# A change to a kernel

A Trainium2 kernel in raw Bass. Each change is traced through the code before it is run; then its result is given, and at the end why.

## The inputs

From the reference program:

~~~python
kernel_name = 'mk_conv_preact_d2_conv_nhwc1024_r4_ba72b6'
~~~

The reference program's inputs, by name, type and shape:

~~~text
x: float32 [8, 16, 16, 256]
L0_conv_w_qkv0: float32 [256, 768]
L0_conv_w_out0: float32 [256, 256]
L0_conv_w_qkv1: float32 [256, 768]
L0_conv_w_out1: float32 [256, 256]
L1_conv_Wq: float32 [256, 256]
L1_conv_bq: float32 [256]
L1_conv_Wk: float32 [256, 256]
L1_conv_bk: float32 [256]
L1_conv_Wv: float32 [256, 256]
L1_conv_bv: float32 [256]
L1_conv_Wo: float32 [256, 256]
L1_conv_bo: float32 [256]
L1_conv_sigma: float32 [1]
~~~

## The kernel

This version passes the check below. Parts that the changes do not touch are left out, as marked.

~~~python
import concourse.bass as bass
from concourse import mybir
from contextlib import ExitStack
FP32 = mybir.dt.float32
FP32R = mybir.dt.float32r
INT32 = mybir.dt.int32
ALU = mybir.AluOpType
ACT = mybir.ActivationFunctionType
AX = mybir.AxisListType
BATCHES, SIDE, DIM = 8, 16, 256
TOKENS = SIDE * SIDE
P = 128
TT = TOKENS // P
CC = DIM // P
HEAD = 16
GROUP = 8
EPS = 1e-5
QUAD = 32
QUADS = P // QUAD
ACT_KV = 3
TILES = 2 * TT
PAIR = 32
PAIRS = P // PAIR
FOUR = 2 * PAIR
HALVES = P // FOUR
SEQS = P // SIDE
NEAR = SEQS // HALVES
FAR = 1.0e30
def tile_of(n):
    return 1 - n // TT, n % TT
def build(nc, x, w_qkv0, w_out0, w_qkv1, w_out1, wq, bq, wk, bk, wv, bv, wo, bo, sigma, out):
    with ExitStack() as ctx:
        def sb(name, shape, dt=FP32):
            return ctx.enter_context(nc.sbuf_tensor(name, shape, dt))
        def sem(name):
            return ctx.enter_context(nc.semaphore(name))
# ... lines 37 to 71 left out
        row_mask = sb("row_mask", [P, P])
        col_mask = sb("col_mask", [P, TT, TOKENS])
# ... lines 74 to 91 left out
        k_v = sb("k_v", [P, 2, TT, 2, DIM])
# ... lines 93 to 105 left out
        row_term = sb("row_term", [P, TT])
        log_row = sb("log_row", [P, TT, P])
        log_col = sb("log_col", [P, TT, TOKENS])
# ... lines 109 to 118 left out
        bank = [ctx.enter_context(nc.psum_tensor(f"bank{i}", [P, 512], FP32)) for i in range(8)]
        trans_bank, stat_bank = bank[0], bank[1]
        kv_bank = bank[2:4]
        qkv_bank = bank[4:6]
        ot_bank = bank[2:4]
        y_bank, t_bank = bank[6], bank[6]
        proj_bank, q_bank = [bank[0], bank[2], bank[4], bank[5]], [bank[7], bank[4]]
        norm_bank, final_s_bank = [bank[0], bank[6]], bank[2]
        vp_bank, at_bank, pv_bank = bank[7], bank[7], bank[7]
        x_loaded, stored = sem("x_loaded"), sem("stored")
        w_loaded = [sem(f"w_loaded{i}") for i in range(2)]
        wout_loaded, l1_loaded, bias_loaded = sem("wout_loaded"), sem("l1_loaded"), sem("bias_loaded")
        iota_done, const_step, consts_ready = sem("iota_done"), sem("const_step"), sem("consts_ready")
# ... lines 132 to 140 left out
        rstd_ready = [sem(f"rstd_ready{k}") for k in range(2)]
        coef_ready = [sem(f"coef_ready{k}") for k in range(2)]
        xn_ready = [sem(f"xn_ready{k}") for k in range(2)]
        xn_hi_done = [sem(f"xn_hi_done{k}") for k in range(2)]
        xn_split = [sem(f"xn_split{k}") for k in range(2)]
        res_loaded, turned = sem("res_loaded"), sem("turned")
        kv_proj, kv_act, kv_dve = sem("kv_proj"), sem("kv_act"), sem("kv_dve")
        v_cleared, v_placed = sem("v_cleared"), [sem(f"v_placed{axis}") for axis in range(2)]
        q_proj, q_taken = sem("q_proj"), sem("q_taken")
        pe_waited = sem("pe_waited")
        kv_ready, o_ready = sem("kv_ready"), sem("o_ready")
        kv_masked, kv_masked_act = sem("kv_masked"), sem("kv_masked_act")
        o_even_done, o_done, ot_ready = sem("o_even_done"), sem("o_done"), sem("ot_ready")
# ... lines 154 to 158 left out
        s_ready, logits_done, max_ready = sem("s_ready"), sem("logits_done"), sem("max_ready")
# ... lines 160 to 162 left out
        pv_ready, out_ready = sem("pv_ready"), sem("out_ready")
        x_dram = x.rearrange("b h w d -> b (h w) d")
        out_dram = out.rearrange("b h w d -> b (h w) d")
        def by_axis(ap, axis):
            return ap.rearrange("p (h w) -> p w h", h=SIDE) if axis == 0 else ap.rearrange("p (h w) -> p h w", h=SIDE)
        block = ctx.enter_context(nc.Block())
        @block.sync
        def _(sp):
# ... lines 171 to 173 left out
            def load_residual(b):
                sp.dma_start(x_res[:, :, :], x_dram[bass.ds(b, 1), :, :].rearrange("a (t p) d -> p (a t) d", p=P)
                             ).then_inc(res_loaded, 16)
            def store_y(b):
                sp.wait_ge(out_ready, b + 1)
                sp.dma_start(out_dram[bass.ds(b, 1), :, :].rearrange("a (t p) d -> p (a t) d", p=P), y_out[:, :, :]
                             ).then_inc(stored, 16)
            load_x(0)
            sp.dma_start(wqkv_in[:, 1, :, :], w_qkv1.rearrange("(c p) n -> p c n", p=P)).then_inc(w_loaded[1], 16)
            for i, w in enumerate((wq, wk)):
                sp.dma_start(wl1[:, i, :, :], w.rearrange("(c p) n -> p c n", p=P)).then_inc(l1_loaded, 16)
            for i, w in enumerate((w_out0, w_out1)):
                sp.dma_start(wout_in[:, i, :, :], w.rearrange("(c p) n -> p c n", p=P)).then_inc(wout_loaded, 16)
            for i, vector in enumerate((bq, bk, bv)):
                sp.dma_start(bias_in[:, i, :], vector.rearrange("(c p) -> p c", p=P), allow_slow_non_contiguous=True).then_inc(bias_loaded, 16)
            sp.dma_start(sig[:, :], sigma.rearrange("(a n) -> a n", a=1).partition_broadcast(P)).then_inc(bias_loaded, 16)
            load_residual(0)
            sp.dma_start(bo_row[:, :], bo.rearrange("(a n) -> a n", a=1).partition_broadcast(P)).then_inc(bias_loaded, 16)
            def place_v(b, axis):
                if axis == 1:
                    sp.wait_ge(kv_act, ACT_KV * b + TT)
                else:
                    sp.wait_ge(kv_dve, b + 1)
                for s in range(SEQS):
                    tokens = slice(s * SIDE, (s + 1) * SIDE)
                    sp.dma_start(v_wide[tokens, axis, :, s % NEAR, :], k_v[tokens, axis, :, 1, :]).then_inc(v_placed[axis], 16)
            def next_x(b):
                sp.wait_ge(xt_ready[0], b)
                load_x(b)
            def next_residual(b):
                sp.wait_ge(x1_ready, b)
                load_residual(b)
            def batch(b, has_prev, next_batches):
                if next_batches >= 2:
                    next_x(b + 2)
# ... lines 209 to 214 left out
            next_x(1)
            sp.wait_ge(v_cleared, 1)
            place_v(0, 1)
            place_v(0, 0)
# ... lines 219 to 223 left out
            store_y(BATCHES - 1)
            sp.wait_ge(stored, 16 * BATCHES)
        @block.gpsimd
        def _(pool):
# ... lines 228 to 247 left out
            turn(0)
            def batch(b, has_prev, has_next):
                if has_next:
                    inverse_root(0, b + 1)
# ... lines 252 to 255 left out
                pool.wait_ge(x1_ready, b + 1)
                pool.wait_ge(out_ready, b)
                for t in range(TT):
                    last = pool.tensor_tensor(x1b[:, t, :], x1[:, t, :], bias_out[:, :], ALU.add)
# ... lines 260 to 276 left out
        def _(act):
# ... lines 278 to 280 left out
            def normalise(k, b):
                act.wait_ge(coef_ready[k], b + 1)
                act.wait_ge(xn_split[k], b)
                if k == 0:
                    act.wait_ge(turned, b)
                for c in range(CC):
                    last = act.activation(xn[k][:, c, :], norm_bank[k][:, c * TOKENS:(c + 1) * TOKENS], ACT.Identity,
                                          bias=nbias[k][:, c:c + 1], scale=rstd[k][:, c:c + 1])
                last.then_inc(xn_ready[k], 1)
            def take_kv(b, i):
                axis, t = tile_of(i)
                src = proj_bank[i]
                act.wait_ge(kv_proj, TILES * b + i + 1)
                act.activation(k_v[:, axis, t, :, :].rearrange("p i d -> p (i d)"), src[:, :], ACT.Copy).then_inc(kv_act, 1)
            def take_q(b, i):
                act.wait_ge(q_proj, 2 * b + i + 1)
                act.activation(q[:, 1 - i, :, :].rearrange("p c n -> p (c n)"), q_bank[i][:, :], ACT.Copy).then_inc(q_taken, 1)
            def mask_kv(b, axis):
                act.wait_ge(kv_ready, 2 * b + 2 - axis)
                for head in range(FOUR // HEAD):
                    own = slice(head % 2 * HEAD, (head % 2 + 1) * HEAD)
                    last = act.activation(kv[axis][:, 1, :, :, :, head // 2, own].rearrange("p t c s e -> p (t c s) e"),
                                          kv_bank[1][:, :].rearrange("p (a e) -> p a e", e=PAIR)[:, :, own], ACT.Copy,
                                          scale=head_scale[:, head:head + 1])
                last.then_inc(kv_masked_act, 1)
            def take_even(b, axis):
                act.wait_ge(o_ready, 2 * b + 2 - axis)
                for r in range(HALVES):
                    src = qkv_bank[r][:, :].rearrange("p (m s a) -> p m s a", m=TT * CC, s=2)
                    act.activation(o_even[:, r, :, :], src[:, :, 0, :], ACT.Copy, scale=parity[:, 0:1]).then_inc(o_even_done, 1)
            def split_o(b, axis):
                act.wait_ge(ot_ready, 2 * b + 2 - axis)
                for c in range(CC):
                    last = act.activation(by_axis(o_hi[:, axis, c, :], axis),
                                          ot_bank[1 - axis][:, c * TOKENS:(c + 1) * TOKENS].rearrange("p (s i) -> p s i", s=SIDE), ACT.Copy)
                last.then_inc(o_hi_done, 1)
            def exponentials(b, t):
                act.wait_ge(max_ready, b + 1)
                act.activation(exp_row[:, t, :], log_row[:, t, :], ACT.Exp, bias=neg_max[:, 0, t:t + 1],
                               accum_out=exp_sum[:, 0, t:t + 1])
                act.activation(exp_col[:, t, :], log_col[:, t, :], ACT.Exp, bias=neg_max[:, 1, t:t + 1],
                               accum_out=exp_sum[:, 1, t:t + 1]).then_inc(exp_done, 1)
            def split_attn(b):
                act.wait_ge(at_ready, b + 1)
                act.activation(at_hi[:, :, :, :].rearrange("p j i q -> p (j i q)"), at_bank[:, :], ACT.Copy).then_inc(at_hi_done, 1)
            def high_t(b):
                act.wait_ge(t_ready, b + 1)
                for c in range(CC):
                    last = act.activation(t_hi[:, c, :], t_bank[:, c * TOKENS:(c + 1) * TOKENS], ACT.Identity, bias=c1[:, c:c + 1])
                last.then_inc(t_hi_done, 1)
            def high_values(b):
                act.wait_ge(vp_ready, b + 1)
                act.activation(vp_hi[:, :, :].rearrange("p t d -> p (t d)"), vp_bank[:, :], ACT.Copy).then_inc(vp_hi_done, 1)
            def attention(b, has_prev, has_next):
                mask_kv(b, 1)
                if has_prev:
                    high_t(b - 1)
                    high_values(b - 1)
                take_even(b, 1)
                mask_kv(b, 0)
                if has_next:
                    normalise(0, b + 1)
                take_even(b, 0)
                split_o(b, 1)
                if has_prev:
                    exponentials(b - 1, 0)
                if has_next:
                    take_kv(b + 1, 0)
                    take_q(b + 1, 0)
                if has_prev:
                    exponentials(b - 1, 1)
                split_o(b, 0)
                if has_next:
                    take_kv(b + 1, 1)
                    take_kv(b + 1, 2)
            def project(b, has_prev, has_next):
                if has_prev:
                    split_attn(b - 1)
                normalise(1, b)
                if has_next:
                    take_q(b + 1, 1)
            def high_qkv(axis):
                act.wait_ge(w_loaded[axis], 16)
                act.activation(wqkv_hi[:, axis, :, 0:DIM], wqkv_in[:, axis, :, 0:DIM], ACT.Copy, scale=DIM ** -0.5)
                act.activation(wqkv_hi[:, axis, :, DIM:3 * DIM], wqkv_in[:, axis, :, DIM:3 * DIM], ACT.Copy).then_inc(w_hi_done, 1)
            act.wait_ge(const_step, 1)
            act.activation(head_f[:, :], head_i[:, :], ACT.Copy).then_inc(head_ready, 1)
            high_qkv(1)
            high_qkv(0)
# ... lines 370 to 372 left out
            act.activation(wout_hi[:, :, :, :].rearrange("p a c n -> p (a c n)"),
                           wout_in[:, :, :, :].rearrange("p a c n -> p (a c n)"), ACT.Copy).then_inc(w_hi_done, 1)
            def high_fold(dst, step):
                act.wait_ge(fold_ready, step)
                act.activation(dst[:, :, :].rearrange("p c n -> p (c n)"), y_bank[:, :], ACT.Copy).then_inc(fold_hi_done, 1)
            high_fold(g_hi, 1)
            for i in range(ACT_KV):
                take_kv(0, i)
            take_q(0, 0)
            take_q(0, 1)
            high_fold(wvo_hi, 3)
            attention(0, False, True)
            project(0, False, True)
            with act.Fori(1, BATCHES - 1) as b:
                attention(b, True, True)
                project(b, True, True)
            attention(BATCHES - 1, True, False)
            project(BATCHES - 1, True, False)
            high_t(BATCHES - 1)
            high_values(BATCHES - 1)
# ... lines 393 to 396 left out
        def _(dve):
            steps = [0]
            def const(inst):
                inst.then_inc(const_step, 1)
                steps[0] += 1
                dve.wait_ge(const_step, steps[0])
# ... lines 403 to 413 left out
            def statistics(k, b):
                dve.wait_ge(xt_ready[k], b + 1)
                for c in range(CC):
                    last = dve.bn_stats(moments[k][:, c, :], norm_bank[k][:, c * TOKENS:(c + 1) * TOKENS])
                last.then_inc(norm_step[k], 1)
                dve.wait_ge(norm_step[k], 4 * b + 1)
                dve.memset(gate[:, :], 0.0)
                for c in range(CC):
                    last = dve.bn_aggr(mv[k][:, c, :], moments[k][:, c, :])
                last.then_inc(stat_in[k], 1)
            def spread(k, b):
                dve.wait_ge(stat_sum[k], 2 * b + 1)
                dve.tensor_copy(gmean[k][:, :], stat_bank[:, 0:CC]).then_inc(norm_step[k], 1)
                dve.wait_ge(norm_step[k], 4 * b + 2)
                dve.tensor_tensor(shift[k][:, 0, :], mv[k][:, :, 0], gmean[k][:, :], ALU.subtract).then_inc(norm_step[k], 1)
                dve.wait_ge(norm_step[k], 4 * b + 3)
                dve.tensor_tensor(shift[k][:, 1, :], shift[k][:, 0, :], shift[k][:, 0, :], ALU.mult).then_inc(norm_step[k], 1)
                dve.wait_ge(norm_step[k], 4 * b + 4)
                dve.tensor_tensor(shift[k][:, 0, :], shift[k][:, 1, :], mv[k][:, :, 1], ALU.add).then_inc(stat_in[k], 1)
            def variance(k, b):
                dve.wait_ge(stat_sum[k], 2 * b + 2)
                dve.tensor_scalar(var_eps[k][:, :], stat_bank[:, CC:2 * CC], EPS, None, ALU.add).then_inc(var_ready[k], 1)
            def coefficients(k, b):
                dve.wait_ge(rstd_ready[k], b + 1)
                dve.scalar_tensor_tensor(nbias[k][:, :], gmean[k][:, :], -1.0, rstd[k][:, :], ALU.mult, ALU.mult).then_inc(coef_ready[k], 1)
            def split_xn(k, b):
                dve.wait_ge(xn_ready[k], b + 1)
                dve.tensor_copy(xn_hi[k][:, :, :], xn[k][:, :, :]).then_inc(xn_hi_done[k], 1)
                dve.wait_ge(xn_hi_done[k], b + 1)
                dve.tensor_tensor(xn_lo[k][:, :, :], xn[k][:, :, :], xn_hi[k][:, :, :].bitcast(FP32), ALU.subtract).then_inc(xn_split[k], 1)
            def take_kv(b, i):
                axis, t = tile_of(i)
                src = proj_bank[i]
                dve.wait_ge(kv_act, ACT_KV * (b + 1))
                dve.wait_ge(kv_proj, TILES * b + i + 1)
                dve.tensor_copy(k_v[:, axis, t, :, :].rearrange("p i d -> p (i d)"), src[:, :]).then_inc(kv_dve, 1)
            def mask_kv(b, axis):
                dve.wait_ge(kv_ready, 2 * b + 2 - axis)
                for pair in range(2):
                    last = dve.tensor_tensor(kv[axis][:, 0, :, :, :, pair, :].rearrange("p t c s e -> p (t c s) e"),
                                             kv_bank[0][:, :].rearrange("p (a e) -> p a e", e=PAIR),
                                             block_mask[:, pair * PAIR:(pair + 1) * PAIR].unsqueeze(1).broadcast_to([P, TT * CC * NEAR, PAIR]),
                                             ALU.mult)
                last.then_inc(kv_masked, 1)
            def take_odd(b, axis):
                for r in range(HALVES):
                    dve.wait_ge(o_even_done, 4 * b + 2 * (1 - axis) + r + 1)
                    src = qkv_bank[r][:, :].rearrange("p (m s a) -> p m s a", m=TT * CC, s=2)
                    last = dve.scalar_tensor_tensor(
                        o_tok[:, axis, :, :].rearrange("p t (c h a) -> p (t c) h a", c=CC, h=HALVES)[:, :, r, :],
                        src[:, :, 1, :], parity[:, 1:2], o_even[:, r, :, :], ALU.mult, ALU.add)
                last.then_inc(o_done, 1)
            def split_o(b, axis):
                dve.wait_ge(o_hi_done, 2 * b + 2 - axis)
                for c in range(CC):
                    last = dve.tensor_tensor(by_axis(o_lo[:, axis, c, :], axis),
                                             ot_bank[1 - axis][:, c * TOKENS:(c + 1) * TOKENS].rearrange("p (s i) -> p s i", s=SIDE),
                                             by_axis(o_hi[:, axis, c, :].bitcast(FP32), axis), ALU.subtract)
                last.then_inc(o_lo_done, 1)
            def logits(b, s_bank):
                dve.wait_ge(row_done, b + 1)
                dve.wait_ge(s_ready, TT * (b + 1))
                for t in range(TT):
                    dve.scalar_tensor_tensor(log_row[:, t, :], s_bank[:, t * TOKENS + t * P:t * TOKENS + (t + 1) * P],
                                             row_term[:, t:t + 1], row_mask[:, :], ALU.add, ALU.add)
                    last = dve.scalar_tensor_tensor(log_col[:, t, :], s_bank[:, t * TOKENS:(t + 1) * TOKENS],
                                                    row_term[:, t:t + 1], col_mask[:, t, :], ALU.add, ALU.add)
                last.then_inc(logits_done, 1)
            def maxima(b):
                dve.wait_ge(logits_done, b + 1)
                dve.tensor_reduce(neg_max[:, 0, :], log_row[:, :, :], AX.X, ALU.max, negate=True)
                dve.tensor_reduce(neg_max[:, 1, :], log_col[:, :, :], AX.X, ALU.max, negate=True).then_inc(max_ready, 1)
            def split_attn(b):
                dve.wait_ge(at_hi_done, b + 1)
                dve.tensor_tensor(at_lo[:, :, :, :].rearrange("p j i q -> p (j i q)"), at_bank[:, :],
                                  at_hi[:, :, :, :].rearrange("p j i q -> p (j i q)").bitcast(FP32), ALU.subtract).then_inc(at_lo_done, 1)
            def final_sum(b):
                dve.wait_ge(pv_ready, TT * (b + 1))
                dve.wait_ge(x1b_ready, b + 1)
                dve.wait_ge(stored, 16 * b)
                dve.tensor_tensor(y_out[:, :, :].rearrange("p t d -> p (t d)"), pv_bank[:, :],
                                  x1b[:, :, :].rearrange("p t d -> p (t d)"), ALU.add).then_inc(out_ready, 1)
            def invert_sums(b):
                dve.wait_ge(exp_done, TT * (b + 1))
                dve.reciprocal(inv_sum[:, :, :], exp_sum[:, :, :]).then_inc(sums_inverted, 1)
# ... lines 499 to 508 left out
            def low_t(b):
                dve.wait_ge(t_hi_done, b + 1)
                for c in range(CC):
                    last = dve.scalar_tensor_tensor(t_lo[:, c, :], t_bank[:, c * TOKENS:(c + 1) * TOKENS], c1[:, c:c + 1],
                                                    t_hi[:, c, :].bitcast(FP32), ALU.add, ALU.subtract)
                last.then_inc(t_lo_done, 1)
            def take_row_term(b):
                dve.wait_ge(row_ready, b + 1)
                dve.tensor_scalar(row_term[:, :], stat_bank[:, 2 * CC:2 * CC + TT], s0[:, :], None, ALU.add).then_inc(row_done, 1)
            def low_values(b):
                dve.wait_ge(vp_hi_done, b + 1)
                dve.tensor_tensor(vp_lo[:, :, :].rearrange("p t d -> p (t d)"), vp_bank[:, :],
                                  vp_hi[:, :, :].rearrange("p t d -> p (t d)").bitcast(FP32), ALU.subtract).then_inc(vp_lo_done, 1)
            def attention(b, has_prev, has_next):
                if has_next:
                    statistics(0, b + 1)
                mask_kv(b, 1)
                if has_prev:
                    take_row_term(b - 1)
                if has_next:
                    spread(0, b + 1)
                if has_prev:
                    low_t(b - 1)
                    low_values(b - 1)
                take_odd(b, 1)
                if has_next:
                    variance(0, b + 1)
                mask_kv(b, 0)
                if has_next:
                    coefficients(0, b + 1)
                if has_prev:
                    logits(b - 1, y_bank)
                if has_next:
                    split_xn(0, b + 1)
                take_odd(b, 0)
                split_o(b, 1)
                if has_prev:
                    maxima(b - 1)
                split_o(b, 0)
            def project(b, has_prev, has_next):
                if has_prev:
                    invert_sums(b - 1)
                dve.wait_ge(y_ready, b + 1)
                dve.wait_ge(res_loaded, 16 * (b + 1))
                dve.wait_ge(x1b_ready, b)
                dve.tensor_tensor(x1[:, :, :].rearrange("p t d -> p (t d)"), y_bank[:, :],
                                  x_res[:, :, :].rearrange("p t d -> p (t d)"), ALU.add).then_inc(x1_ready, 1)
                statistics(1, b)
                if has_prev:
                    split_attn(b - 1)
                if has_next:
                    take_kv(b + 1, 3)
                spread(1, b)
                variance(1, b)
                coefficients(1, b)
                if has_prev:
                    final_sum(b - 1)
                split_xn(1, b)
            def low_qkv(axis):
                dve.wait_ge(w_hi_done, 2 - axis)
                dve.scalar_tensor_tensor(wqkv_lo[:, axis, :, 0:DIM], wqkv_in[:, axis, :, 0:DIM], DIM ** -0.5,
                                         wqkv_hi[:, axis, :, 0:DIM].bitcast(FP32), ALU.mult, ALU.subtract)
                dve.tensor_tensor(wqkv_lo[:, axis, :, DIM:3 * DIM], wqkv_in[:, axis, :, DIM:3 * DIM],
                                  wqkv_hi[:, axis, :, DIM:3 * DIM].bitcast(FP32), ALU.subtract).then_inc(w_split, 1)
# ... lines 573 to 580 left out
            const(dve.tensor_copy(parity[:, 1:2], par_i[:, :]))
            dve.tensor_scalar(parity[:, 0:1], parity[:, 1:2], -1.0, 1.0, ALU.mult, ALU.add).then_inc(consts_ready, 1)
            low_qkv(1)
            coefficients(0, 0)
# ... lines 585 to 591 left out
            def low_fold(lo, hi, step):
                dve.wait_ge(fold_hi_done, step)
                dve.tensor_tensor(lo[:, :, :].rearrange("p c n -> p (c n)"), y_bank[:, :],
                                  hi[:, :, :].rearrange("p c n -> p (c n)").bitcast(FP32), ALU.subtract).then_inc(fold_split, 1)
# ... lines 596 to 606 left out
            for t in range(TT):
                last = dve.tensor_scalar(hcol[:, t:t + 1], pi[:, 1:2], float(t * SIDE // TT), None, ALU.add)
            const(last)
            masks = [(row_mask[:, :], P, 2, pi[:, 2:3], 1, pi[:, 1:2])]
            masks += [(col_mask[:, t, :], TOKENS, 1, hcol[:, t:t + 1], 2, pi[:, 2:3]) for t in range(TT)]
            for i, (mask, width, along, mine, across, same) in enumerate(masks):
                if i == 1:
                    take_kv(0, 3)
                inside, dist = scratch[:, 0, 0:width], scratch[:, 1, 0:width]
                dve.tensor_scalar(dist, ji[:, along, 0:width], mine, None, ALU.subtract)
                const(dve.tensor_scalar(inside, ji[:, across, 0:width], same, None, ALU.is_equal))
                const(dve.tensor_tensor(dist, dist, inside, ALU.mult))
                const(dve.tensor_tensor(dist, dist, dist, ALU.mult))
                dve.tensor_scalar(inside, inside, -1.0, FAR, ALU.add, ALU.mult)
                const(dve.tensor_scalar(dist, dist, neg_gw[:, :], None, ALU.mult))
                const(dve.tensor_tensor(mask, dist, inside, ALU.add))
            dve.wait_ge(fold_ready, 2)
            dve.tensor_copy(r_col[:, :], stat_bank[:, 8:8 + CC])
            dve.tensor_copy(c1[:, :], stat_bank[:, 10:10 + CC]).then_inc(bias_step, 1)
            dve.tensor_copy(s0[:, :], stat_bank[:, 12:13]).then_inc(bias_step, 1)
            dve.tensor_tensor(bias_out[:, :], kv_bank[0][:, 0:DIM], bo_row[:, :], ALU.add).then_inc(bias_step, 1)
            low_fold(wvo_lo, wvo_hi, 2)
            attention(0, False, True)
            project(0, False, True)
            with dve.Fori(1, BATCHES - 1) as b:
                attention(b, True, True)
                project(b, True, True)
            attention(BATCHES - 1, True, False)
            project(BATCHES - 1, True, False)
            take_row_term(BATCHES - 1)
            low_t(BATCHES - 1)
            logits(BATCHES - 1, final_s_bank)
            maxima(BATCHES - 1)
            low_values(BATCHES - 1)
            invert_sums(BATCHES - 1)
            last_weights()
            split_attn(BATCHES - 1)
            final_sum(BATCHES - 1)
        @block.tensor
        def _(pe):
            def product(dst, pairs, first=True, final=True):
                passes = [(a, b) for (a_hi, a_lo), (b_hi, b_lo) in pairs
                          for a, b in ((a_hi, b_hi), (a_hi, b_lo), (a_lo, b_hi))]
                for i, (a, b) in enumerate(passes):
                    last = pe.matmul(dst, a, b, start=(first and i == 0), stop=(final and i == len(passes) - 1))
                return last
            def transpose_tokens(src, dst):
                for c in range(CC):
                    for t in range(TT):
                        last = pe.transpose(dst[:, c * TOKENS + t * P:c * TOKENS + (t + 1) * P],
                                            src[:, t, c * P:(c + 1) * P], ident[:, :])
                return last
            def group_mean(k, b):
                pe.wait_ge(stat_in[k], 2 * b + 1)
                pe.matmul(stat_bank[:, 0:CC], group_avg[:, :], mv[k][:, :, 0], start=True, stop=True).then_inc(stat_sum[k], 1)
            def group_variance(k, b):
                pe.wait_ge(stat_in[k], 2 * b + 2)
                pe.matmul(stat_bank[:, CC:2 * CC], group_avg[:, :], shift[k][:, 0, :], start=True, stop=True).then_inc(stat_sum[k], 1)
            def project_kv(b, i):
                axis, t = tile_of(i)
                if i == 0:
                    pe.wait_ge(xn_split[0], b + 1)
                if i == TT:
                    pe.wait_ge(turned, b + 1)
                hi, lo = (xt_hi, xt_lo) if axis == 0 else (xn_hi[0], xn_lo[0])
                product(proj_bank[i][:, :],
                        [((hi[:, c, t * P:(t + 1) * P], lo[:, c, t * P:(t + 1) * P]),
                          (wqkv_hi[:, axis, c, DIM:3 * DIM], wqkv_lo[:, axis, c, DIM:3 * DIM])) for c in range(CC)]
                        ).then_inc(kv_proj, 1)
            def project_q(b, i):
                axis = 1 - i
                hi, lo = (xt_hi, xt_lo) if axis == 0 else (xn_hi[0], xn_lo[0])
                if i == 1:
                    pe.wait_ge(kv_act, ACT_KV * (b + 1))
                for m in range(CC):
                    last = product(q_bank[i][:, m * TOKENS:(m + 1) * TOKENS],
                                   [((wqkv_hi[:, axis, c, m * P:(m + 1) * P], wqkv_lo[:, axis, c, m * P:(m + 1) * P]),
                                     (hi[:, c, :], lo[:, c, :])) for c in range(CC)])
                last.then_inc(q_proj, 1)
            def carry():
                pe.sem_inc(pe_waited, 1)
            def key_value(b, axis):
                if axis == 1:
                    pe.wait_ge(kv_act, ACT_KV * b + TT)
                else:
                    pe.wait_ge(kv_act, ACT_KV * (b + 1))
                    pe.wait_ge(kv_dve, b + 1)
                pe.wait_ge(v_placed[axis], 16 * SEQS * (b + 1))
                carry()
                for t in range(TT):
                    for c in range(CC):
                        for r in range(HALVES):
                            rows = slice(FOUR * r, FOUR * (r + 1))
                            first = (t * CC + c) * P
                            for pair in range(PAIRS):
                                channels = slice(c * P + pair * PAIR, c * P + (pair + 1) * PAIR)
                                last = pe.matmul(kv_bank[r][pair * PAIR:(pair + 1) * PAIR, first:first + P],
                                                 k_v[rows, axis, t, 0, channels], v_wide[rows, axis, t, :, channels], start=True, stop=True)
                last.then_inc(kv_ready, 1)
            def queries(b, axis):
                pe.wait_ge(kv_masked, 2 * b + 2 - axis)
                pe.wait_ge(kv_masked_act, 2 * b + 2 - axis)
                if axis == 1:
                    pe.wait_ge(q_taken, 2 * (b + 1))
                    pe.wait_ge(kv_dve, b + 1)
                else:
                    pe.wait_ge(o_done, 2 * b + 1)
                carry()
                for t in range(TT):
                    for c in range(CC):
                        for r in range(HALVES):
                            rows = slice(FOUR * r, FOUR * (r + 1))
                            to = (t * CC + c) * 2 * FOUR
                            for quad in range(QUADS):
                                first = t * P + quad * QUAD
                                pair = 2 * (quad % 2)
                                last = pe.matmul(qkv_bank[r][quad * QUAD:(quad + 1) * QUAD, to:to + 2 * FOUR],
                                                 q[rows, axis, c, first:first + QUAD],
                                                 kv[axis][rows, quad // 2, t, c, pair:pair + 2, :, :], start=True, stop=True)
                last.then_inc(o_ready, 1)
            def transpose_output(b, axis):
                pe.wait_ge(o_done, 2 * b + 2 - axis)
                for c in range(CC):
                    for t in range(TT):
                        last = pe.transpose(ot_bank[1 - axis][:, c * TOKENS + t * P:c * TOKENS + (t + 1) * P],
                                            o_tok[:, axis, t, c * P:(c + 1) * P], ident[:, :])
                last.then_inc(ot_ready, 1)
            def project_out(b, axis):
                pe.wait_ge(o_lo_done, 2 * b + 2 - axis)
                for t in range(TT):
                    last = product(y_bank[:, t * DIM:(t + 1) * DIM],
                                   [((o_hi[:, axis, c, t * P:(t + 1) * P], o_lo[:, axis, c, t * P:(t + 1) * P]),
                                     (wout_hi[:, axis, c, :], wout_lo[:, axis, c, :])) for c in range(CC)],
                                   first=(axis == 1 and t == 0), final=(axis == 0 and t == TT - 1))
                if axis == 0:
                    last.then_inc(y_ready, 1)
# ... lines 743 to 749 left out
            def project_row(b):
                for t in range(TT):
                    for c in range(CC):
                        last = pe.matmul(stat_bank[:, 2 * CC + t:2 * CC + t + 1], xn[1][:, c, t * P:(t + 1) * P],
                                         r_col[:, c:c + 1], start=(c == 0), stop=(c == CC - 1))
                last.then_inc(row_ready, 1)
            def project_values(b):
# ... lines 757 to 760 left out
                last.then_inc(vp_ready, 1)
            def scores(b, t, s_bank):
                pe.wait_ge(t_lo_done, b + 1)
                product(s_bank[:, t * TOKENS:(t + 1) * TOKENS],
                        [((t_hi[:, c, t * P:(t + 1) * P], t_lo[:, c, t * P:(t + 1) * P]),
                          (xn_hi[1][:, c, :], xn_lo[1][:, c, :])) for c in range(CC)]).then_inc(s_ready, 1)
# ... lines 767 to 774 left out
            def weighted_values(b, i):
                pe.wait_ge(at_lo_done, b + 1)
                product(pv_bank[:, i * DIM:(i + 1) * DIM],
                        [((at_hi[:, j, i, :], at_lo[:, j, i, :]), (vp_hi[:, j, :], vp_lo[:, j, :])) for j in range(TT)]
                        ).then_inc(pv_ready, 1)
            def transpose_x(b):
                pe.wait_ge(x_loaded, 16 * (b + 1))
                transpose_tokens(x_in, norm_bank[0]).then_inc(xt_ready[0], 1)
            def attention(b, has_prev, has_next):
                if has_next:
                    pe.wait_ge(kv_act, ACT_KV * b + 1)
                    transpose_x(b + 1)
                key_value(b, 1)
                if has_prev:
                    pe.wait_ge(xn_split[1], b)
                    project_row(b - 1)
                    project_t(b - 1)
                    pe.wait_ge(row_done, b)
                if has_next:
                    group_mean(0, b + 1)
                if has_prev:
                    if not has_next:
                        pe.wait_ge(out_ready, b - 1)
                    project_values(b - 1)
                queries(b, 1)
                key_value(b, 0)
                if has_next:
                    group_variance(0, b + 1)
                if has_prev:
                    scores(b - 1, 0, y_bank)
                    scores(b - 1, 1, y_bank)
                queries(b, 0)
                transpose_output(b, 1)
                if has_next:
                    project_kv(b + 1, 0)
                    if has_prev:
                        pe.wait_ge(vp_lo_done, b)
                    project_q(b + 1, 0)
                if has_prev:
                    pe.wait_ge(logits_done, b)
                else:
                    pe.wait_ge(w_split, 3)
                    pe.wait_ge(fold_split, 2)
                project_out(b, 1)
                transpose_output(b, 0)
                if has_next:
                    project_kv(b + 1, 1)
                project_out(b, 0)
            def project(b, has_prev, has_next):
                if has_next:
                    project_kv(b + 1, 2)
                pe.wait_ge(x1_ready, b + 1)
                transpose_tokens(x1, norm_bank[1]).then_inc(xt_ready[1], 1)
                if has_prev:
                    if has_next:
                        pe.wait_ge(q_taken, 2 * (b + 1) + 1)
                    transpose_weights(b - 1)
                if has_next:
                    project_kv(b + 1, 3)
                group_mean(1, b)
                if has_prev:
                    weighted_values(b - 1, 0)
                group_variance(1, b)
                if has_prev:
                    weighted_values(b - 1, 1)
                if has_next:
                    project_q(b + 1, 1)
            pe.wait_ge(consts_ready, 1)
            transpose_x(0)
            group_mean(0, 0)
            group_variance(0, 0)
            pe.wait_ge(l1_loaded, 4 * 16)
            for e in range(CC):
# ... lines 848 to 856 left out
            project_kv(0, 0)
            project_kv(0, 1)
            pe.wait_ge(w_split, 2)
            project_kv(0, 2)
            project_kv(0, 3)
            project_q(0, 0)
            project_q(0, 1)
            pe.wait_ge(bias_step, 2)
            for i, (weight, vector) in enumerate(((0, 1), (1, 0))):
                for m in range(CC):
                    for e in range(CC):
                        pe.matmul(stat_bank[:, 8 + 2 * i + m:9 + 2 * i + m], wl1[:, weight, e, m * P:(m + 1) * P],
                                  bias_in[:, vector, e:e + 1], start=(e == 0), stop=(e == CC - 1))
# ... lines 870 to 876 left out
            for m in range(CC):
                for e in range(CC):
                    last = pe.matmul(y_bank[:, m * DIM:(m + 1) * DIM], wl1[:, 2, e, m * P:(m + 1) * P], wo_t[:, e, :],
                                     start=(e == 0), stop=(e == CC - 1))
            last.then_inc(fold_ready, 1)
            pe.wait_ge(bias_step, 5)
            attention(0, False, True)
            project(0, False, True)
            with pe.Fori(1, BATCHES - 1) as b:
                attention(b, True, True)
                project(b, True, True)
            attention(BATCHES - 1, True, False)
            project(BATCHES - 1, True, False)
            pe.wait_ge(xn_ready[1], BATCHES)
            project_row(BATCHES - 1)
            project_t(BATCHES - 1)
            pe.wait_ge(out_ready, BATCHES - 1)
            project_values(BATCHES - 1)
            scores(BATCHES - 1, 0, final_s_bank)
# ... lines 896 to 899 left out
_INS = ['x', 'L0_conv_w_qkv0', 'L0_conv_w_out0', 'L0_conv_w_qkv1', 'L0_conv_w_out1', 'L1_conv_Wq', 'L1_conv_bq',
        'L1_conv_Wk', 'L1_conv_bk', 'L1_conv_Wv', 'L1_conv_bv', 'L1_conv_Wo', 'L1_conv_bo', 'L1_conv_sigma']
_OUTS = [((8, 16, 16, 256), 'float32')]
def kernel(**inputs):
# ... lines 904 to 909 left out
    for name in _INS:
        a = _np.ascontiguousarray(inputs[name])
        arrays[f"in_{name}_dram"] = a
        args.append(nc.dram_tensor(f"in_{name}_dram", a.shape, _mybir.dt.from_np(a.dtype), kind="ExternalInput").ap())
    for i, (shape, dtype) in enumerate(_OUTS):
        dt = _mybir.dt.from_np(_np.dtype(dtype))
        args.append(nc.dram_tensor(f"out_{i}_dram", shape, dt, kind="ExternalOutput").ap())
# ... lines 917 to 920 left out
~~~

## The check

Each version is built for the chip and then run in the instruction-level simulator with its race detector on. The run must end, and the outputs must be finite and agree with the reference within bounds. A version can fail by a data race, a semaphore race, a deadlock, NaN or inf, wrong values, a read of memory that it has not written, or a refusal by the build. The simulator fills memory that was never written with NaN and refuses most reads of bytes that still belong to an earlier tile. The race detector takes semaphore waits and drains, with what follows from them, as order. Queue order serves between TensorE's matmuls and transposes, except in the row-tile case below; on another engine it does not order a compute instruction's write after an earlier compute instruction's read, whatever the distance. It also counts as data races, when nothing orders them, two engines on one PSUM bank and 32-partition quadrant, reads included; two matmuls from different row tiles of one tiling mode into one bank and quadrant; and two Pool instructions in which different Q7 cores both read or both write the same 16 partitions, the cores being counted from each operand's start partition. A wait on an engine's compute instruction covers its earlier compute instructions. Most reads of SBUF or PSUM bytes last written under another tensor's name are refused, padding included.

## Change 1, to the kernel above

~~~diff
--- before.py
+++ after.py
@@ -17,7 +17,6 @@
 EPS = 1e-5
 QUAD = 32
 QUADS = P // QUAD
-ACT_KV = 3
 TILES = 2 * TT
 PAIR = 32
 PAIRS = P // PAIR
@@ -122,7 +121,7 @@
         qkv_bank = bank[4:6]
         ot_bank = bank[2:4]
         y_bank, t_bank = bank[6], bank[6]
-        proj_bank, q_bank = [bank[0], bank[2], bank[4], bank[5]], [bank[7], bank[4]]
+        proj_bank, q_bank = [bank[0], bank[2], bank[4], bank[5]], [bank[7], bank[7]]
         norm_bank, final_s_bank = [bank[0], bank[6]], bank[2]
         vp_bank, at_bank, pv_bank = bank[7], bank[7], bank[7]
         x_loaded, stored = sem("x_loaded"), sem("stored")
@@ -144,7 +143,7 @@
         xn_hi_done = [sem(f"xn_hi_done{k}") for k in range(2)]
         xn_split = [sem(f"xn_split{k}") for k in range(2)]
         res_loaded, turned = sem("res_loaded"), sem("turned")
-        kv_proj, kv_act, kv_dve = sem("kv_proj"), sem("kv_act"), sem("kv_dve")
+        kv_proj, kv_taken = sem("kv_proj"), sem("kv_taken")
         v_cleared, v_placed = sem("v_cleared"), [sem(f"v_placed{axis}") for axis in range(2)]
         q_proj, q_taken = sem("q_proj"), sem("q_taken")
         pe_waited = sem("pe_waited")
@@ -190,10 +189,7 @@
             load_residual(0)
             sp.dma_start(bo_row[:, :], bo.rearrange("(a n) -> a n", a=1).partition_broadcast(P)).then_inc(bias_loaded, 16)
             def place_v(b, axis):
-                if axis == 1:
-                    sp.wait_ge(kv_act, ACT_KV * b + TT)
-                else:
-                    sp.wait_ge(kv_dve, b + 1)
+                sp.wait_ge(kv_taken, TILES * b + TT * (2 - axis))
                 for s in range(SEQS):
                     tokens = slice(s * SIDE, (s + 1) * SIDE)
                     sp.dma_start(v_wide[tokens, axis, :, s % NEAR, :], k_v[tokens, axis, :, 1, :]).then_inc(v_placed[axis], 16)
@@ -291,7 +287,7 @@
                 axis, t = tile_of(i)
                 src = proj_bank[i]
                 act.wait_ge(kv_proj, TILES * b + i + 1)
-                act.activation(k_v[:, axis, t, :, :].rearrange("p i d -> p (i d)"), src[:, :], ACT.Copy).then_inc(kv_act, 1)
+                act.activation(k_v[:, axis, t, :, :].rearrange("p i d -> p (i d)"), src[:, :], ACT.Copy).then_inc(kv_taken, 1)
             def take_q(b, i):
                 act.wait_ge(q_proj, 2 * b + i + 1)
                 act.activation(q[:, 1 - i, :, :].rearrange("p c n -> p (c n)"), q_bank[i][:, :], ACT.Copy).then_inc(q_taken, 1)
@@ -332,32 +328,33 @@
                 act.wait_ge(vp_ready, b + 1)
                 act.activation(vp_hi[:, :, :].rearrange("p t d -> p (t d)"), vp_bank[:, :], ACT.Copy).then_inc(vp_hi_done, 1)
             def attention(b, has_prev, has_next):
-                mask_kv(b, 1)
+                take_even(b, 1)
+                mask_kv(b, 0)
                 if has_prev:
                     high_t(b - 1)
                     high_values(b - 1)
-                take_even(b, 1)
-                mask_kv(b, 0)
                 if has_next:
                     normalise(0, b + 1)
                 take_even(b, 0)
                 split_o(b, 1)
-                if has_prev:
-                    exponentials(b - 1, 0)
                 if has_next:
                     take_kv(b + 1, 0)
                     take_q(b + 1, 0)
-                if has_prev:
+                split_o(b, 0)
+                if has_prev:
+                    exponentials(b - 1, 0)
                     exponentials(b - 1, 1)
-                split_o(b, 0)
+            def project(b, has_prev, has_next):
                 if has_next:
                     take_kv(b + 1, 1)
                     take_kv(b + 1, 2)
-            def project(b, has_prev, has_next):
                 if has_prev:
                     split_attn(b - 1)
+                if has_next:
+                    take_kv(b + 1, 3)
                 normalise(1, b)
                 if has_next:
+                    mask_kv(b + 1, 1)
                     take_q(b + 1, 1)
             def high_qkv(axis):
                 act.wait_ge(w_loaded[axis], 16)
@@ -376,11 +373,12 @@
                 act.wait_ge(fold_ready, step)
                 act.activation(dst[:, :, :].rearrange("p c n -> p (c n)"), y_bank[:, :], ACT.Copy).then_inc(fold_hi_done, 1)
             high_fold(g_hi, 1)
-            for i in range(ACT_KV):
+            for i in range(TILES):
                 take_kv(0, i)
             take_q(0, 0)
             take_q(0, 1)
             high_fold(wvo_hi, 3)
+            mask_kv(0, 1)
             attention(0, False, True)
             project(0, False, True)
             with act.Fori(1, BATCHES - 1) as b:
@@ -441,12 +439,6 @@
                 dve.tensor_copy(xn_hi[k][:, :, :], xn[k][:, :, :]).then_inc(xn_hi_done[k], 1)
                 dve.wait_ge(xn_hi_done[k], b + 1)
                 dve.tensor_tensor(xn_lo[k][:, :, :], xn[k][:, :, :], xn_hi[k][:, :, :].bitcast(FP32), ALU.subtract).then_inc(xn_split[k], 1)
-            def take_kv(b, i):
-                axis, t = tile_of(i)
-                src = proj_bank[i]
-                dve.wait_ge(kv_act, ACT_KV * (b + 1))
-                dve.wait_ge(kv_proj, TILES * b + i + 1)
-                dve.tensor_copy(k_v[:, axis, t, :, :].rearrange("p i d -> p (i d)"), src[:, :]).then_inc(kv_dve, 1)
             def mask_kv(b, axis):
                 dve.wait_ge(kv_ready, 2 * b + 2 - axis)
                 for pair in range(2):
@@ -470,17 +462,15 @@
                                              ot_bank[1 - axis][:, c * TOKENS:(c + 1) * TOKENS].rearrange("p (s i) -> p s i", s=SIDE),
                                              by_axis(o_hi[:, axis, c, :].bitcast(FP32), axis), ALU.subtract)
                 last.then_inc(o_lo_done, 1)
-            def logits(b, s_bank):
+            def logits(b, t, s_bank):
                 dve.wait_ge(row_done, b + 1)
                 dve.wait_ge(s_ready, TT * (b + 1))
-                for t in range(TT):
-                    dve.scalar_tensor_tensor(log_row[:, t, :], s_bank[:, t * TOKENS + t * P:t * TOKENS + (t + 1) * P],
-                                             row_term[:, t:t + 1], row_mask[:, :], ALU.add, ALU.add)
-                    last = dve.scalar_tensor_tensor(log_col[:, t, :], s_bank[:, t * TOKENS:(t + 1) * TOKENS],
-                                                    row_term[:, t:t + 1], col_mask[:, t, :], ALU.add, ALU.add)
-                last.then_inc(logits_done, 1)
+                dve.scalar_tensor_tensor(log_row[:, t, :], s_bank[:, t * TOKENS + t * P:t * TOKENS + (t + 1) * P],
+                                         row_term[:, t:t + 1], row_mask[:, :], ALU.add, ALU.add)
+                dve.scalar_tensor_tensor(log_col[:, t, :], s_bank[:, t * TOKENS:(t + 1) * TOKENS],
+                                         row_term[:, t:t + 1], col_mask[:, t, :], ALU.add, ALU.add).then_inc(logits_done, 1)
             def maxima(b):
-                dve.wait_ge(logits_done, b + 1)
+                dve.wait_ge(logits_done, TT * (b + 1))
                 dve.tensor_reduce(neg_max[:, 0, :], log_row[:, :, :], AX.X, ALU.max, negate=True)
                 dve.tensor_reduce(neg_max[:, 1, :], log_col[:, :, :], AX.X, ALU.max, negate=True).then_inc(max_ready, 1)
             def split_attn(b):
@@ -522,25 +512,25 @@
             def attention(b, has_prev, has_next):
                 if has_next:
                     statistics(0, b + 1)
-                mask_kv(b, 1)
-                if has_prev:
+                take_odd(b, 1)
+                mask_kv(b, 0)
+                if has_next:
+                    spread(0, b + 1)
+                if has_prev:
+                    low_t(b - 1)
                     take_row_term(b - 1)
                 if has_next:
-                    spread(0, b + 1)
-                if has_prev:
-                    low_t(b - 1)
+                    variance(0, b + 1)
+                    coefficients(0, b + 1)
+                if has_prev:
                     low_values(b - 1)
-                take_odd(b, 1)
-                if has_next:
-                    variance(0, b + 1)
-                mask_kv(b, 0)
-                if has_next:
-                    coefficients(0, b + 1)
-                if has_prev:
-                    logits(b - 1, y_bank)
                 if has_next:
                     split_xn(0, b + 1)
+                if has_prev:
+                    logits(b - 1, 0, y_bank)
                 take_odd(b, 0)
+                if has_prev:
+                    logits(b - 1, 1, y_bank)
                 split_o(b, 1)
                 if has_prev:
                     maxima(b - 1)
@@ -556,13 +546,13 @@
                 statistics(1, b)
                 if has_prev:
                     split_attn(b - 1)
-                if has_next:
-                    take_kv(b + 1, 3)
                 spread(1, b)
                 variance(1, b)
                 coefficients(1, b)
                 if has_prev:
                     final_sum(b - 1)
+                if has_next:
+                    mask_kv(b + 1, 1)
                 split_xn(1, b)
             def low_qkv(axis):
                 dve.wait_ge(w_hi_done, 2 - axis)
@@ -610,8 +600,6 @@
             masks = [(row_mask[:, :], P, 2, pi[:, 2:3], 1, pi[:, 1:2])]
             masks += [(col_mask[:, t, :], TOKENS, 1, hcol[:, t:t + 1], 2, pi[:, 2:3]) for t in range(TT)]
             for i, (mask, width, along, mine, across, same) in enumerate(masks):
-                if i == 1:
-                    take_kv(0, 3)
                 inside, dist = scratch[:, 0, 0:width], scratch[:, 1, 0:width]
                 dve.tensor_scalar(dist, ji[:, along, 0:width], mine, None, ALU.subtract)
                 const(dve.tensor_scalar(inside, ji[:, across, 0:width], same, None, ALU.is_equal))
@@ -626,6 +614,7 @@
             dve.tensor_copy(s0[:, :], stat_bank[:, 12:13]).then_inc(bias_step, 1)
             dve.tensor_tensor(bias_out[:, :], kv_bank[0][:, 0:DIM], bo_row[:, :], ALU.add).then_inc(bias_step, 1)
             low_fold(wvo_lo, wvo_hi, 2)
+            mask_kv(0, 1)
             attention(0, False, True)
             project(0, False, True)
             with dve.Fori(1, BATCHES - 1) as b:
@@ -635,7 +624,8 @@
             project(BATCHES - 1, True, False)
             take_row_term(BATCHES - 1)
             low_t(BATCHES - 1)
-            logits(BATCHES - 1, final_s_bank)
+            logits(BATCHES - 1, 0, final_s_bank)
+            logits(BATCHES - 1, 1, final_s_bank)
             maxima(BATCHES - 1)
             low_values(BATCHES - 1)
             invert_sums(BATCHES - 1)
@@ -676,8 +666,6 @@
             def project_q(b, i):
                 axis = 1 - i
                 hi, lo = (xt_hi, xt_lo) if axis == 0 else (xn_hi[0], xn_lo[0])
-                if i == 1:
-                    pe.wait_ge(kv_act, ACT_KV * (b + 1))
                 for m in range(CC):
                     last = product(q_bank[i][:, m * TOKENS:(m + 1) * TOKENS],
                                    [((wqkv_hi[:, axis, c, m * P:(m + 1) * P], wqkv_lo[:, axis, c, m * P:(m + 1) * P]),
@@ -686,11 +674,7 @@
             def carry():
                 pe.sem_inc(pe_waited, 1)
             def key_value(b, axis):
-                if axis == 1:
-                    pe.wait_ge(kv_act, ACT_KV * b + TT)
-                else:
-                    pe.wait_ge(kv_act, ACT_KV * (b + 1))
-                    pe.wait_ge(kv_dve, b + 1)
+                pe.wait_ge(kv_taken, TILES * b + TT * (2 - axis))
                 pe.wait_ge(v_placed[axis], 16 * SEQS * (b + 1))
                 carry()
                 for t in range(TT):
@@ -706,9 +690,9 @@
             def queries(b, axis):
                 pe.wait_ge(kv_masked, 2 * b + 2 - axis)
                 pe.wait_ge(kv_masked_act, 2 * b + 2 - axis)
+                pe.wait_ge(q_taken, 2 * b + 2 - axis)
                 if axis == 1:
-                    pe.wait_ge(q_taken, 2 * (b + 1))
-                    pe.wait_ge(kv_dve, b + 1)
+                    pe.wait_ge(kv_taken, TILES * (b + 1))
                 else:
                     pe.wait_ge(o_done, 2 * b + 1)
                 carry()
@@ -782,9 +766,10 @@
                 transpose_tokens(x_in, norm_bank[0]).then_inc(xt_ready[0], 1)
             def attention(b, has_prev, has_next):
                 if has_next:
-                    pe.wait_ge(kv_act, ACT_KV * b + 1)
+                    pe.wait_ge(kv_taken, TILES * b + 1)
                     transpose_x(b + 1)
-                key_value(b, 1)
+                queries(b, 1)
+                key_value(b, 0)
                 if has_prev:
                     pe.wait_ge(xn_split[1], b)
                     project_row(b - 1)
@@ -793,30 +778,29 @@
                 if has_next:
                     group_mean(0, b + 1)
                 if has_prev:
+                    pe.wait_ge(q_taken, 2 * (b + 1))
                     if not has_next:
                         pe.wait_ge(out_ready, b - 1)
                     project_values(b - 1)
-                queries(b, 1)
-                key_value(b, 0)
                 if has_next:
                     group_variance(0, b + 1)
+                queries(b, 0)
                 if has_prev:
                     scores(b - 1, 0, y_bank)
                     scores(b - 1, 1, y_bank)
-                queries(b, 0)
                 transpose_output(b, 1)
                 if has_next:
                     project_kv(b + 1, 0)
                     if has_prev:
                         pe.wait_ge(vp_lo_done, b)
                     project_q(b + 1, 0)
-                if has_prev:
-                    pe.wait_ge(logits_done, b)
+                transpose_output(b, 0)
+                if has_prev:
+                    pe.wait_ge(logits_done, TT * b)
                 else:
                     pe.wait_ge(w_split, 3)
                     pe.wait_ge(fold_split, 2)
                 project_out(b, 1)
-                transpose_output(b, 0)
                 if has_next:
                     project_kv(b + 1, 1)
                 project_out(b, 0)
@@ -838,6 +822,11 @@
                 if has_prev:
                     weighted_values(b - 1, 1)
                 if has_next:
+                    key_value(b + 1, 1)
+                    if has_prev:
+                        pe.wait_ge(out_ready, b)
+                    else:
+                        pe.wait_ge(q_taken, 2 * (b + 1) + 1)
                     project_q(b + 1, 1)
             pe.wait_ge(consts_ready, 1)
             transpose_x(0)
@@ -860,6 +849,7 @@
             project_kv(0, 2)
             project_kv(0, 3)
             project_q(0, 0)
+            pe.wait_ge(q_taken, 1)
             project_q(0, 1)
             pe.wait_ge(bias_step, 2)
             for i, (weight, vector) in enumerate(((0, 1), (1, 0))):
@@ -880,6 +870,7 @@
                                      start=(e == 0), stop=(e == CC - 1))
             last.then_inc(fold_ready, 1)
             pe.wait_ge(bias_step, 5)
+            key_value(0, 1)
             attention(0, False, True)
             project(0, False, True)
             with pe.Fori(1, BATCHES - 1) as b:
~~~

### Trace

1. Hunks in order.
 - `ACT_KV` is removed. `q_bank` becomes bank 7 twice. `kv_act`/`kv_dve` become one semaphore, `kv_taken`.
 - SP: `place_v` waits on `kv_taken`.
 - ACT: all four `take_kv` run here. `mask_kv(b+1, 1)` moves into `project(b)`. The exponentials move behind `split_o(b, 0)`. The prologue gains `mask_kv(0, 1)`.
 - DVE: `take_kv` is dropped. `logits` runs per t, with two `logits_done` increments. `attention` is reordered, with `spread(0, b+1)` ahead of `low_t` and `take_row_term`. `mask_kv(b+1, 1)` moves into `project`.
 - PE: new waits on `kv_taken`, `q_taken`, `out_ready`. `queries(b, 1)` and `key_value(b, 0)` open `attention`. `key_value(b+1, 1)` moves to the end of `project`. `transpose_output(b, 0)` goes ahead of `project_out(b, 1)`.

2. `kv_taken` counts. ACT is its only incrementer, four per batch. Tiles 0 and 1 (axis 1) give 4b+2, and tiles 2 and 3 give 4b+4. `TILES * b + TT * (2 - axis)` gives 2 and 4 at b=0, 6 and 8 at b=1, 30 and 32 at b=7. These match the tile order, so no ambiguous wait appears.

3. Does `place_v(1, 1)` overwrite `v_wide` while `key_value(0, 1)` reads it? It waits for `kv_taken` 6, so `take_kv(1, 1)` has seen `kv_proj` 6. That increment comes from a matmul issued after both key_value calls of batch 0. The Trainium skill's TensorE page says matmuls start and complete in program order, so those reads are over.

4. Banks 2 and 3 under the moved `key_value(1, 1)`. Bank 2 last held `project_kv(1, 1)`, read by `take_kv(1, 1)`, and `kv_taken` 6 covers it. Bank 3 held the transposed output of axis 0, and `project_out(0, 0)` waited for `o_lo_done` 2. In the prologue, `bias_step` 5 covers the `bias_out` read of bank 2. Both are closed by printed waits.

5. Banks 4 and 5. `queries(b, 1)` waits for `kv_taken` 4(b+1), so projections 2 and 3 are evacuated. `queries(b, 0)` waits for `o_done` 2b+1. `project_kv(b+1, 2)` follows `transpose_output(b, 0)`, which waits for `o_done` 2b+2. Ordered.

6. Bank 7. `project_q(0, 1)` waits for `q_taken` 1. `project_q(1, 0)` follows `queries(0, 0)`, which waited for `q_taken` 2. In `project(0)`, `project_q(1, 1)` waits for `q_taken` 3, raised by `take_q(1, 0)` in ACT `attention(0)`. In batch 1, `project_values(0)` would wait for `q_taken` 4. The writes reuse the bank only after its readers finish.

7. Does batch 0 run through?
 - PE issues `key_value(0, 1)`, then `transpose_x(1)`, `queries(0, 1)`, `key_value(0, 0)`, and `group_mean(0, 1)` with no `row_done` wait, since `has_prev` is false.
 - DVE does `mask_kv(0, 1)`, `statistics(0, 1)`, `take_odd(0, 1)`, `mask_kv(0, 0)`, `spread(0, 1)`.
 - `spread(0, 1)` wants `stat_sum[0]` 3, which `group_mean(0, 1)` supplies as the third increment after two in the prologue. `group_variance(0, 1)` brings it to 4.
 - `project(0)`: DVE and ACT `mask_kv(1, 1)` want `kv_ready` 3. PE's `key_value(1, 1)` needs tiles 0 and 1 and the placed v. SP's `batch` is partly left out, and nothing printed blocks it.
 - Batch 0 has no visible cycle.

8. Batch 1, the first with `has_prev`. Does DVE's new order agree with PE's? The diff leaves in place in PE `attention`: `project_row(b - 1)`, `project_t(b - 1)`, `pe.wait_ge(row_done, b)`, and only then `group_mean(0, b + 1)`. At b=1 PE waits for `row_done` 1 before it issues `group_mean(0, 2)`.

9. Who increments `row_done`? Only `take_row_term`: `dve.tensor_scalar(row_term[:, :], ...).then_inc(row_done, 1)`. The first call is `take_row_term(0)` in DVE `attention(1)`. The new DVE order there is `statistics(0, 2)`, `take_odd(1, 1)`, `mask_kv(1, 0)`, `spread(0, 2)`, `low_t(0)`, `take_row_term(0)`. Before the change `take_row_term` stood ahead of `spread`.

10. `spread(0, 2)` opens with `dve.wait_ge(stat_sum[k], 2 * b + 1)`, so it needs `stat_sum[0]` at 5. The count at that point is 4: means and variances of batches 0 and 1. The fifth increment is the matmul of `group_mean(0, 2)`, which sits behind PE's `row_done` wait. `group_mean(0, 2)` is issued nowhere else.

11. The cycle: DVE `spread(0, 2)` waits on PE `group_mean(0, 2)`; PE waits on `row_done` 1; `row_done` 1 is produced by `take_row_term(0)`, behind `spread(0, 2)` on DVE. Each engine follows its own stream, so neither can step past its wait. Could an excess count let one through? `stat_sum[0]` gets exactly two per batch and `row_done` is at 0, so no. `project_t` is left out, yet it is PE work; whatever it waits for, PE cannot get beyond `row_done`.

12. Do DVE and PE meet anything worse before that point?
 - PE `queries(1, 1)` waits for masks already issued in `project(0)`.
 - `key_value(1, 0)` follows it, after the masks of axis 1 have been read.
 - `project_row(0)` writes `stat_bank` after `xn_split[1]` 1, when DVE's `variance(1, 0)` read is already behind. DVE does not touch that bank again until the blocked `spread`.
 - ACT proceeds to `high_t(0)` and `high_values(0)`, and then lacks `vp_ready`, since `project_values(0)` is behind PE's wait.

13. Remaining places. `logits_done` waits are scaled to `TT * b` and `TT * (b + 1)`, matching two increments. `log_row` reuse is covered by `invert_sums` waiting on `exp_done`. These do not decide anything.

14. Weighing: the cycle in steps 8 to 11 is certain on every schedule in the first trip of the Fori loop, and no race or bad value shows in the printed batch 0. The forecast is that all engines stall in batch 1, with DVE held at `stat_sum[0]` 5 and PE at `row_done` 1.

Verdict before the run: it deadlocks (chance of passing: 3 in 100).

### Result

The version deadlocked.

~~~text
DeadlockException: Deadlock detected!
simulate(): machine quiescent with 8 timeline(s) still parked — deadlock:
  Core 0: DVE waits for PE, PE waits for DVE.
  The program has branches, so an instruction said to be still to come may never run.
  Core 0: DVE is stuck at I-721 (TensorCopy, kernel.py:424): stat_sum0 (Sem125) is 4 and must be >= 5. PE I-1434 (Matmult, kernel.py:651) would add 1, but comes 1 instruction after I-1988, where PE is stuck; 1 more instruction would add to it.
  Core 0: PE is stuck at I-1988 (FusedRegOps, just before kernel.py:651): row_done (Sem165) is 0 and must be >= 1. DVE I-738 (TensorScalarPtr, kernel.py:507) would add 1, but comes 9 instructions after I-721, where DVE is stuck; 2 more instructions would add to it.
  Core 0: PL is stuck at I-229 (TensorTensor, kernel.py:239): var_ready0 (Sem127) is 2 and must be >= 3. DVE I-742 (TensorScalarPtr, kernel.py:433) would add 1, but comes 11 instructions after I-721, where DVE is stuck.
  Core 0: ACT is stuck at I-374 (Activation, kernel.py:329): vp_ready (Sem166) is 0 and must be >= 1. PE I-1447 (Matmult, kernel.py:641) would add 1, but comes 13 instructions after I-1988, where PE is stuck; 2 more instructions would add to it.
  Core 0: SP is stuck at I-127 (DMACopy, kernel.py:195): kv_taken (Sem142) is 8 and must be >= 10. ACT I-395 (Activation, kernel.py:290) would add 1, but comes 11 instructions after I-374, whe
~~~

## Trying a fix

Step 11 found this: DVE I-721 in `spread(0, 2)` holds `stat_sum0` at 4, short of 5; PE I-1988 holds `row_done` at 0. PL, ACT and the cut-off SP line follow from it. `take_row_term` must precede `spread`; dropping PE's wait would expose its `stat_bank` read.

~~~diff
--- before.py
+++ after.py
@@ -515,9 +515,10 @@
                 take_odd(b, 1)
                 mask_kv(b, 0)
+                if has_prev:
+                    take_row_term(b - 1)
                 if has_next:
                     spread(0, b + 1)
                 if has_prev:
                     low_t(b - 1)
-                    take_row_term(b - 1)
                 if has_next:
                     variance(0, b + 1)
~~~

`take_row_term(0)` needs only `row_ready`, raised by PE before its `row_done` wait, so `group_mean(0, 2)` can issue and `spread(0, 2)` follows. `low_t` still precedes `scores`, and every count stays the same. The later part of batch 1, with the moved `logits`, exponentials and masks, never ran; a hidden fault there or in the left-out Pool and SP lines remains the risk. The printed waits there are consistent, so passing is likely. Chance of passing: 83 in 100.

The patched version passed the check.

The patched version passed, though not on a chip: the cycle is gone and the order behind it ran clean. The patch cures the fault. The try names each semaphore by the engine that waits on it: it is PE, stuck at I-1988, that keeps `stat_sum0` at 4, and DVE, stuck at I-721, that keeps `row_done` at 0. It gives up the change's placing of `spread` and `low_t` ahead of `take_row_term`, and nothing else. "`take_row_term` must precede `spread`" holds only while PE keeps `pe.wait_ge(row_done, b)` ahead of `group_mean(0, b + 1)`; with the change's DVE order, moving that call between `project_t(b - 1)` and the wait would also break the cycle, and the wait would still keep `group_variance` off the bank while `take_row_term` reads it. That is not run.

## Why change 1 failed

The rule comes from the code: a wait cannot be met by an increment that can come only after it, on its own engine or through another engine's wait. The Trainium skill's hang page lists unsatisfiable waits as a cause of hangs. Before the change, `take_row_term(b - 1)` stood ahead of `spread(0, b + 1)`, in PE's order; batch 0 has no `row_done` wait. A chip would hang too; that is not run.

The trace in hindsight. The forecast was right. Steps 8 to 11 decided it, and they hold. The result confirms the wait values in steps 10 and 11, and the ACT stall on `vp_ready` in step 12. Three places touched left-out lines: the `bias_step` count in step 4, of whose five increments only three are printed, SP's `batch` in step 7, where SP turned out to be only downstream, and `project_t` in step 11, where PE got as far as the `row_done` wait. The first run could not settle the reordered parts behind the cycle; the patched version ran through them and passed.

To carry over. When calls with waits or increments are reordered on any engine, list the waits and increments of every engine that takes part, in order, for each form of the trip (first, middle and last), and check that no wait needs an increment that can come only after that wait, directly or through another engine.
